# A change to a kernel

A Trainium2 kernel in Tile for eight cores. Each change is traced through the code before it is run; then its result is given, and at the end why.

## The inputs

From the reference program:

~~~python
kernel_name = 'mk_recurrent_d2_jaxref_r4_f5de78'
~~~

The reference program's inputs, by name, type and shape, before any split over the cores:

~~~text
L0_attn_x: bfloat16 [8, 512, 256]
L0_attn_w_qkv: bfloat16 [768, 256]
L0_attn_w_swiglu: bfloat16 [512, 256]
L0_attn_w_out: bfloat16 [256, 256]
L0_ffn_router_w1: bfloat16 [256, 128]
L0_ffn_router_w2: bfloat16 [128, 16]
L0_ffn_w1: bfloat16 [16, 256, 512]
L0_ffn_w2: bfloat16 [16, 256, 512]
L0_ffn_w3: bfloat16 [16, 512, 256]
L1_attn_ln_scale: bfloat16 [256]
L1_attn_ln_bias: bfloat16 [256]
L1_attn_wq: bfloat16 [256, 256]
L1_attn_wk: bfloat16 [256, 256]
L1_attn_wv: bfloat16 [256, 256]
L1_ffn_Wr: bfloat16 [256, 8]
L1_ffn_rb: bfloat16 [8]
L1_ffn_W1: bfloat16 [8, 256, 512]
L1_ffn_W2: bfloat16 [8, 512, 256]
L1_ffn_W3: bfloat16 [8, 256, 512]
L1_ffn_Ws1: bfloat16 [256, 512]
L1_ffn_Ws2: bfloat16 [512, 256]
L1_ffn_Ws3: bfloat16 [256, 512]
~~~

## The kernel

This version passes the check below. Parts that the changes do not touch are left out, as marked.

~~~python
import concourse.bass as bass
import concourse.tile as tile
from concourse import mybir
from concourse.masks import make_identity
BF = mybir.dt.bfloat16
F32 = mybir.dt.float32
I32 = mybir.dt.int32
A = mybir.AluOpType
AF = mybir.ActivationFunctionType
AX = mybir.AxisListType
P = 128
def input_shard_spec():
    return {"L0_attn_x": (("core_a", "core_b", "hbm"), None, None)}
def rev(ap, n):
    pat = [list(s) for s in ap.ap]
    return bass.AP(ap.tensor, ap.offset + (n - 1), [pat[0], [-1, n]])
def kernel(tc, ins, outs):
    nc = tc.nc
    V, S, T, G, SP = nc.vector, nc.scalar, nc.tensor, nc.gpsimd, nc.sync
    out = outs[0]
    ins = {k: v[:] for k, v in ins.items()}
    with tc.sbuf_pool(name="const", bufs=1) as cp, tc.sbuf_pool(name="work", bufs=1) as wp, tc.sbuf_pool(name="we", bufs=8) as wep:
        cur_pool = [wp]
        def W(shape, dt, name):
            return cur_pool[0].tile(shape, dt, name=name, tag=name)
        xt = W([P, 4, 256], BF, "xt")
        for h in range(2):
            SP.dma_start(
# ... lines 29 to 41 stand in the diff
        SP.dma_start(out=wo_r[:], in_=ins["L0_attn_w_out"].rearrange("(j p) d -> p j d", p=P))
        ew = []
        def load_pair(s1_, s2_, s3_):
            ts = []
            for nm, s_, pat in (("w1s", s1_, 0), ("w2s", s2_, 0), ("w3s", s3_, 1)):
                n = s_.shape[0]
                t_ = wep.tile([P, 2, 1024], BF, name=nm, tag=nm)
                if pat == 0:
                    v_ = t_[:, 0:n].rearrange("p e (k f) -> p e k f", k=2)
                else:
                    v_ = t_[:, 0:n].rearrange("p e (k f) -> p e k f", k=4)
                SP.dma_start(out=v_, in_=s_.rearrange("e (k p) f -> p e k f", p=P))
                ts.append(v_)
            return ts
        for q in range(8):
            e = slice(2 * q, 2 * q + 2)
            ew.append(load_pair(ins["L0_ffn_w1"][e], ins["L0_ffn_w2"][e], ins["L0_ffn_w3"][e]))
        wqk = cp.tile([P, 2, 2, 256], BF, name="wqk")
        SP.dma_start(out=wqk[:, 0], in_=ins["L1_attn_wq"].rearrange("(k p) e -> p k e", p=P))
        SP.dma_start(out=wqk[:, 1], in_=ins["L1_attn_wk"].rearrange("(k p) e -> p k e", p=P))
        wv = cp.tile([P, 2, 256], BF, name="wv")
        SP.dma_start(out=wv[:], in_=ins["L1_attn_wv"].rearrange("(k p) e -> p k e", p=P))
        lnT = cp.tile([P, 2, 2], BF, name="lnT")
        with nc.allow_non_contiguous_dma("tiny"):
            SP.dma_start(out=lnT[:, 0], in_=ins["L1_attn_ln_scale"].rearrange("(k p) -> p k", p=P))
            SP.dma_start(out=lnT[:, 1], in_=ins["L1_attn_ln_bias"].rearrange("(k p) -> p k", p=P))
        lnTf = cp.tile([P, 2, 2], F32, name="lnTf")
        G.tensor_copy(lnTf[:], lnT[:])
        lnb = cp.tile([P, 2, 256], BF, name="lnb")
        SP.dma_start(out=lnb[:, 0], in_=ins["L1_attn_ln_scale"].partition_broadcast(P))
        SP.dma_start(out=lnb[:, 1], in_=ins["L1_attn_ln_bias"].partition_broadcast(P))
        rbb = cp.tile([P, 8], BF, name="rbb")
        SP.dma_start(out=rbb[:], in_=ins["L1_ffn_rb"].partition_broadcast(P))
        wr = cp.tile([P, 2, 8], BF, name="wr")
        SP.dma_start(out=wr[:], in_=ins["L1_ffn_Wr"].rearrange("(k p) e -> p k e", p=P))
        sw = load_pair(
            ins["L1_ffn_Ws1"].unsqueeze(0), ins["L1_ffn_Ws3"].unsqueeze(0), ins["L1_ffn_Ws2"].unsqueeze(0)
        )
        e1w = [load_pair(*[ins["L1_ffn_" + n][2 * q : 2 * q + 2] for n in ("W1", "W3", "W2")]) for q in range(4)]
        ident = cp.tile([P, P], BF, name="ident")
        make_identity(nc, ident[:])
        ones = cp.tile([P, P], BF, name="ones")
        V.memset(ones[:], 1.0)
        tri = cp.tile([P, P], BF, name="tri")
# ... lines 86 to 93 stand in the diff
        V.memset(cst[:, 2:3], 1.0)
        hmask = cp.tile([P, 8], F32, name="hmask")
        V.tensor_reduce(hmask[:], ident[:].rearrange("p (h d) -> p h d", d=16), AX.X, A.add)
        mhalf = cp.tile([P, 16], F32, name="mhalf")
        V.memset(mhalf[:], -0.5)
        def rsq(o, i):
            G.tensor_tensor(out=o, in0=i, in1=mhalf[:, 0 : i.shape[-1]], op=A.pow)
        def ln_stats(src, name):
            st = W([P, 4, 6], F32, name + "st")
            mv = W([P, 4, 2], F32, name + "mv")
            for i in range(4):
                V.bn_stats(out=st[:, i], in_=src[:, i])
                V.bn_aggr(out=mv[:, i], in_=st[:, i])
            return mv
        with tc.psum_pool(name="ps0", bufs=8) as pp, tc.sbuf_pool(name="work0", bufs=1) as wp0, tc.sbuf_pool(
            name="rot0", bufs=2
        ) as rp:
# ... lines 111 to 258 stand in the diff
            tm = W([P, 2, 64], BF, "tm")
            V.tensor_copy(tm[:], tmp_[:, 0:2])
            mtm = lambda i: tm[:, i % 2, 32 * (i // 2) : 32 * (i // 2) + 16]
            posp = PS([P, 4, 16])
            for i in range(4):
                for j in range(i):
                    T.matmul(posp[:, i], ones[:], mtm(j), start=j == 0, stop=False)
                T.matmul(posp[:, i], tri[:], mtm(i), start=i == 0, stop=True)
            posm = W([P, 4, 16], BF, "posm")
            V.tensor_tensor(
                posm[:].rearrange("p (h j) e -> p h j e", h=2),
                posp[:].rearrange("p (h j) e -> p h j e", h=2),
                tm[:].rearrange("p j (h e) -> p h j e", h=2)[:, :, :, 0:16],
                A.mult,
            )
            tmp2 = PS([P, 2, 64], BF)
            for j in range(2):
                T.transpose(tmp2[:, j], wg[:, j * 128 : j * 128 + 128], ident[0:64, 0:64])
# ... lines 277 to 404 stand in the diff
            vv1 = W([P, 8], F32, "vv1")
            V.tensor_scalar(vv1[:, 0:4], mv1[:, :, 1], 1e-5, None, A.add)
            V.tensor_scalar(vv1[:, 4:8], mv1[:, :, 1], 1.0 + 1e-6, 1e-11, A.mult, A.add)
            rr1 = W([P, 8], F32, "rr1")
            rsq(rr1[:], vv1[:])
            xn1 = W([P, 4, 256], BF, "xn1")
            zn = W([P, 4, 256], BF, "zn")
            for i in range(4):
                V.tensor_scalar(xn1[:, i], x1[:, i], mv1[:, i, 0:1], rr1[:, i : i + 1], A.subtract, A.mult)
                V.tensor_scalar(zn[:, i], x1[:, i], mv1[:, i, 0:1], rr1[:, 4 + i : 5 + i], A.subtract, A.mult)
            xn2 = W([P, 4, 256], BF, "xn2")
            for i in range(4):
                G.tensor_tensor(xn2[:, i], zn[:, i], lnb[:, 0], A.mult)
                G.tensor_tensor(xn2[:, i], xn2[:, i], lnb[:, 1], A.add)
            onesc = W([P, 1], F32, "onesc")
            V.memset(onesc[:], 1.0)
            x1T = W([P, 2, 512], BF, "x1T")
            x2T = W([P, 2, 512], BF, "x2T")
            qT = W([P, 2, 512], BF, "qT")
            kT = W([P, 2, 512], BF, "kT")
            va = W([P, 4, 16, 32], BF, "va")
            G.memset(va[:], 1.0)
# ... lines 427 to 430 left out
            with tc.psum_pool(name="psc", bufs=2) as pc, tc.psum_pool(name="psf", bufs=3) as pf, tc.psum_pool(
                name="pso", bufs=1
            ) as po:
# ... lines 434 to 436 left out
                for i in range(4):
                    for k in range(2):
                        T.transpose(t[:, k, i], xn1[:, i, k * 128 : k * 128 + 128], ident[:])
                S.copy(x1T[:].rearrange("p k c -> p (k c)"), t[:].rearrange("p k i c -> p (k i c)"))
                t = PF([P, 2, 4, 128], BF)
                for i in range(4):
                    for k in range(2):
                        T.transpose(t[:, k, i], zn[:, i, k * 128 : k * 128 + 128], ident[:])
                for k in range(2):
                    V.tensor_scalar(
# ... lines 447 to 450 left out
                        A.mult,
                        A.add,
# ... lines 453 to 459 left out
                V.tensor_scalar(raw[:], lp[:], 1.0 / 16, None, A.mult)
                V.tensor_tensor(sel[:], raw[:], rbb[:].unsqueeze(1).to_broadcast([P, 4, 8]), A.add)
# ... lines 462 to 465 left out
                V.tensor_tensor(mk1[:], sel[:], v8[:, :, 1:2].to_broadcast([P, 4, 8]), A.is_ge)
                tt = W([P, 4, 8], F32, "tt")
                V.tensor_scalar(tt[:], mk1[:], 1.0, 1e30, A.subtract, A.mult)
                V.tensor_tensor(tt[:], tt[:], raw[:], A.add)
                m1 = W([P, 4], F32, "m1")
                V.tensor_reduce(m1[:], tt[:], AX.X, A.max)
                V.tensor_tensor(tt[:], tt[:], m1[:].unsqueeze(2).to_broadcast([P, 4, 8]), A.subtract)
                p8 = W([P, 4, 8], F32, "p8")
                S.activation(p8[:], tt[:], AF.Exp)
                sm1 = W([P, 4], F32, "sm1")
                V.tensor_reduce(sm1[:], p8[:], AX.X, A.add)
                V.reciprocal(sm1[:], sm1[:])
                V.tensor_tensor(w8[:], p8[:], sm1[:].unsqueeze(2).to_broadcast([P, 4, 8]), A.mult)
                for g in range(2):
                    for dst, a in ((qT, 0), (kT, 1)):
# ... lines 481 to 485 left out
                        if a:
                            V.tensor_copy(dst[:, g], ps[:])
                        else:
                            S.copy(dst[:, g], ps[:])
                    for j in range(8):
                        V.tensor_scalar(qm[:, 8 * g + j], qT[:, g], hmask[:, j : j + 1], None, A.mult)
# ... lines 492 to 505 left out
                T.matmul(cnt[:], ones[:, 0:1], mkb[:].rearrange("p i e -> p (i e)"), start=True, stop=True)
                flg = W([1, 16], F32, "flg")
                V.tensor_reduce(flg[:, 0:8], cnt[:].rearrange("p (i e) -> p e i", e=8), AX.X, A.add)
                qkm = W([P, 4], F32, "qkm")
                V.tensor_reduce(qkm[:, 0:2], qT[:], AX.X, A.max, apply_absolute_value=True)
                V.tensor_reduce(qkm[:, 2:4], kT[:], AX.X, A.max, apply_absolute_value=True)
                V.tensor_tensor(qkm[:, 0:2], qkm[:, 0:2], qkm[:, 2:4], A.mult)
# ... lines 513 to 515 left out
                V.tensor_reduce(flg[:, 8:9], bnd[:].rearrange("p g h -> p (g h)"), AX.X, A.max)
                V.tensor_scalar(flg[:, 8:9], flg[:, 8:9], 60.0 * 16, -1.0, A.is_le, A.mult)
                V.tensor_scalar(flg[:, 8:9], flg[:, 8:9], 1.0, None, A.add)
                flgi = W([1, 16], I32, "flgi")
                V.tensor_copy(flgi[:, 0:9], flg[:, 0:9])
                def group(g):
                    pts = [rp.tile([P, 4, 512], BF, name="pts", tag="pts", bufs=5) for _ in range(4)]
                    for kt in range(4):
                        for hp_ in range(2):
# ... lines 525 to 533 left out
                            S.activation(pts[kt][:, 2 * hp_ : 2 * hp_ + 2], sc[:], AF.Exp, scale=1.0 / 16)
# ... lines 535 to 545 left out
                    os_ = rp.tile([P, 512], BF, name="os", tag="os")
                    V.tensor_copy(os_[:], oT[:])
                    t = PF([P, 4, 4, 32], BF)
                    for i in range(4):
                        T.transpose(
                            t[:, i].rearrange("p h d -> p (h d)"), os_[:, i * 128 : i * 128 + 128], ident[:]
                        )
                    rd = rp.tile([P, 4, 4, 1], F32, name="rd", tag="rd")
                    V.reciprocal(rd[:], t[:, :, :, 16:17])
                    V.tensor_tensor(
                        att[:, :, 64 * g : 64 * g + 64].rearrange("p q (a d) -> p q a d", a=4),
                        t[:, :, :, 0:16],
                        rd[:].to_broadcast([P, 4, 4, 16]),
                        A.mult,
                    )
                def expert(wts, e):
                    f1, f3, f2 = wts
                    hT = rp.tile([P, 4, 512], BF, name="hT1", tag="hT1")
                    for fb in range(4):
                        g = PF([P, 512])
                        u = PF([P, 512])
                        for k in range(2):
                            T.matmul(g[:], f3[:, k, fb * 128 : fb * 128 + 128], x1T[:, k], start=k == 0, stop=k == 1)
                        for k in range(2):
                            T.matmul(u[:], f1[:, k, fb * 128 : fb * 128 + 128], x1T[:, k], start=k == 0, stop=k == 1)
                        th = rp.tile([P, 512], BF, name="th7", tag="th5")
                        if e == 8:
                            S.activation(th[:], g[:], AF.Tanh, scale=0.5)
                            a = rp.tile([P, 512], BF, name="a7", tag="a5")
                            V.scalar_tensor_tensor(a[:], th[:], 1.0, g[:], A.add, A.mult)
                        else:
                            S.activation(th[:], g[:], AF.Silu)
                            a = th
                        V.tensor_tensor(hT[:, fb], a[:], u[:], A.mult)
                    for ii in range(2):
                        y = PF([P, 2, 256])
                        for h in range(2):
                            i = 2 * ii + h
                            for fb in range(4):
                                T.matmul(
                                    y[:, h], hT[:, fb, i * 128 : i * 128 + 128], f2[:, fb], start=fb == 0, stop=fb == 3
                                )
                        for h in range(2):
                            i = 2 * ii + h
                            if e == 8:
                                V.tensor_scalar(yacc[:, i], y[:, h], 0.5, None, A.mult)
                            else:
                                V.scalar_tensor_tensor(
                                    yacc[:, i], y[:, h], w8[:, i, e : e + 1], yacc[:, i], A.mult, A.add
                                )
                def max_attention():
                    with tc.For_i(0, 16, 1) as hh:
                        qh = rp.tile([16, 2, 512], BF, name="qh", tag="qh", bufs=1)
                        for a in range(2):
                            ps = PF([16, 512])
                            for k in range(2):
                                T.matmul(
                                    ps[:], wqk[:, a, k, bass.ds(hh * 16, 16)], x2T[:, k], start=k == 0, stop=k == 1
                                )
                            V.tensor_copy(qh[:, a], ps[:])
                        for i in range(4):
                            ps = PF([P, 512])
                            T.matmul(ps[:], qh[:, 0, i * 128 : i * 128 + 128], qh[:, 1], start=True, stop=True)
                            nm = rp.tile([P, 4], F32, name="nm", tag="nm", bufs=1)
                            V.tensor_reduce(nm[:, 0:1], ps[:], AX.X, A.max)
                            V.tensor_scalar(nm[:, 1:2], nm[:, 0:1], -1.0 / 16, None, A.mult)
                            pr = rp.tile([P, 512], BF, name="pr", tag="pr", bufs=1)
                            S.activation(
                                pr[:], ps[:], AF.Exp, bias=nm[:, 1:2], scale=1.0 / 16, accum_out=nm[:, 2:3]
                            )
                            V.reciprocal(nm[:, 3:4], nm[:, 2:3])
                            t = PF([P, 4, 128], BF)
                            for kt in range(4):
                                T.transpose(t[:, kt], pr[:, kt * 128 : kt * 128 + 128], ident[:])
                            pt = rp.tile([P, 4, 128], BF, name="pt", tag="pt", bufs=1)
                            V.tensor_copy(pt[:], t[:])
                            o = PF([P, 16])
                            for kt in range(4):
                                T.matmul(
                                    o[:], pt[:, kt], va[:, kt, bass.ds(hh, 1), 0:16].rearrange("p h d -> p (h d)"),
                                    start=kt == 0, stop=kt == 3,
                                )
                            V.tensor_scalar(att[:, i, bass.ds(hh * 16, 16)], o[:], nm[:, 3:4], None, A.mult)
# ... lines 629 to 632 left out
                _, fl = nc.values_load_multi_w_load_instructions(flgi[:, 0:9], min_val=0, max_val=512)
# ... lines 634 to 640 left out
            for ii in range(2):
                sl = slice(2 * ii, 2 * ii + 2)
                V.tensor_tensor(s1[:, sl], att[:, sl], xn2[:, sl], A.add)
                th = rp.tile([P, 2, 256], BF, name="th8", tag="th6")
                S.activation(th[:], yacc[:, sl], AF.Silu)
                b = rp.tile([P, 2, 256], BF, name="b8", tag="b6")
                V.tensor_tensor(b[:], th[:], s1[:, sl], A.mult)
                V.tensor_tensor(mine[:, sl], b[:], x1[:, sl], A.add)
            every = qm[:].rearrange("p (r a) c -> p r (a c)", r=8)
            with tc.collective(replica_groups=[list(range(8))], shared_outs=[every], sems=1) as cc_:
                (recv,) = cc_.sems
                cc_.remote_dma_broadcast_einops(
                    every, mine[:].rearrange("p i d -> p (i d)"), remote_sem=recv, repeat="R p f -> S p R f"
# ... lines 654 to 659 left out
~~~

## The check

Each version is built for the chip and then run in the instruction-level simulator with its race detector on. The run must end, and the outputs must be finite and agree with the reference within bounds. A version can fail by a data race, a semaphore race, a deadlock, NaN or inf, wrong values, a read of memory that it has not written, or a refusal by the build. The simulator fills memory that was never written with NaN and refuses most reads of bytes that still belong to an earlier tile. Tile gives a tile its slot at its first write; tiles of one tag take their slots in the order in which the code first writes them, while other ready work may be reordered; a deadlock over slots is found when the kernel is built.

## Change 1, to the kernel above

~~~diff
--- before.py
+++ after.py
@@ -29,13 +29,13 @@
                 out=xt[:, 2 * h : 2 * h + 2],
                 in_=ins["L0_attn_x"][0, 256 * h : 256 * h + 256].rearrange("(i p) d -> p i d", p=P),
             )
+        wq_r = cp.tile([P, 6, 256], BF, name="wq_r")
+        SP.dma_start(out=wq_r[:], in_=ins["L0_attn_w_qkv"].rearrange("(j p) d -> p j d", p=P))
         rw1 = cp.tile([P, 2, 128], BF, name="rw1")
         SP.dma_start(out=rw1[:], in_=ins["L0_ffn_router_w1"].rearrange("(k p) f -> p k f", p=P))
         rw2 = cp.tile([P, 32], BF, name="rw2")
         V.memset(rw2[:], 0.0)
         SP.dma_start(out=rw2[:, 0:16], in_=ins["L0_ffn_router_w2"])
-        wq_r = cp.tile([P, 6, 256], BF, name="wq_r")
-        SP.dma_start(out=wq_r[:], in_=ins["L0_attn_w_qkv"].rearrange("(j p) d -> p j d", p=P))
         wsg_r = cp.tile([P, 4, 256], BF, name="wsg_r")
         SP.dma_start(out=wsg_r[:], in_=ins["L0_attn_w_swiglu"].rearrange("(j p) d -> p j d", p=P))
         wo_r = cp.tile([P, 2, 256], BF, name="wo_r")
@@ -86,8 +86,9 @@
         G.affine_select(
             out=tri[:], in_=ones[:], pattern=[[1, P]], compare_op=A.is_ge, fill=0.0, base=0, channel_multiplier=-1
         )
-        iota1 = cp.tile([P, 1, 64], BF, name="iota1")
-        G.iota(iota1[:, 0, :], pattern=[[1, 64]], base=1, channel_multiplier=0, allow_small_or_imprecise_dtypes=True)
+        iota1 = cp.tile([P, 64, 16], BF, name="iota1")
+        G.iota(iota1[:], pattern=[[1, 64], [0, 16]], base=1, channel_multiplier=0, allow_small_or_imprecise_dtypes=True)
+        S.preload_act_table_set("natural_log_exp_and_others")
         cst = cp.tile([P, 4], F32, name="cst")
         V.memset(cst[:, 0:1], 1e-6)
         V.memset(cst[:, 1:2], 1.1920929e-07)
@@ -111,148 +112,163 @@
             cur_pool[0] = wp0
             def PS(shape, dt=F32):
                 return pp.tile(shape, dt, name="ps", tag="ps")
-            mv = ln_stats(xt, "l0")
-            vv = W([P, 8], F32, "vv")
-            V.tensor_scalar(vv[:, 0:4], mv[:, :, 1], 1e-5, None, A.add)
-            EPS = 1.1920929e-07
-            V.tensor_scalar(vv[:, 4:8], mv[:, :, 1], 1.0 + EPS, EPS * 1e-5, A.mult, A.add)
-            rr = W([P, 8], F32, "rr")
-            rsq(rr[:], vv[:])
-            xn = W([P, 4, 256], BF, "xn")
-            for i in range(4):
-                V.tensor_scalar(xn[:, i], xt[:, i], mv[:, i, 0:1], rr[:, i : i + 1], A.subtract, A.mult)
-            cc = W([P, 4], F32, "cc")
-            V.tensor_tensor(cc[:], rr[:, 0:4], vv[:, 0:4], A.mult)
-            V.tensor_tensor(cc[:], cc[:], rr[:, 4:8], A.mult)
-            xnT = W([P, 2, 512], BF, "xnT")
-            t = PS([P, 2, 4, 128], BF)
-            for i in range(4):
+            with tc.manual_schedule(engines={mybir.EngineType.Activation}):
+                mv = ln_stats(xt, "l0")
+                vv = W([P, 8], F32, "vv")
+                V.tensor_scalar(vv[:, 0:4], mv[:, :, 1], 1e-5, None, A.add)
+                EPS = 1.1920929e-07
+                V.tensor_scalar(vv[:, 4:8], mv[:, :, 1], 1.0 + EPS, EPS * 1e-5, A.mult, A.add)
+                rr = W([P, 8], F32, "rr")
+                lrr = W([P, 8], F32, "lrr")
+                S.activation(lrr[:], vv[:], AF.Ln)
+                S.activation(rr[:], lrr[:], AF.Exp, scale=-0.5)
+                xn = W([P, 4, 256], BF, "xn")
+                for i in range(4):
+                    V.tensor_scalar(xn[:, i], xt[:, i], mv[:, i, 0:1], rr[:, i : i + 1], A.subtract, A.mult)
+                wqT = cp.tile([P, 2, 768], BF, name="wqT")
+                wsgT = cp.tile([P, 2, 512], BF, name="wsgT")
+                woT = cp.tile([P, 2, 256], BF, name="woT")
                 for k in range(2):
-                    T.transpose(t[:, k, i], xn[:, i, k * 128 : k * 128 + 128], ident[:])
-            V.tensor_copy(xnT[:, 0], t[:, 0].rearrange("p i c -> p (i c)"))
-            S.copy(xnT[:, 1], t[:, 1].rearrange("p i c -> p (i c)"))
-            hp = PS([P, 512])
-            for k in range(2):
-                T.matmul(hp[:], rw1[:, k], xnT[:, k], start=k == 0, stop=k == 1)
-            hth = W([P, 512], BF, "hth")
-            S.activation(hth[:], hp[:], AF.Tanh, scale=0.5)
-            hs = W([P, 512], BF, "hs")
-            V.scalar_tensor_tensor(hs[:], hth[:], 1.0, hp[:], A.add, A.mult)
-            lgp = PS([64, 256])
-            for h in range(2):
-                T.matmul(lgp[32 * h : 32 * h + 32], rw2[:], hs[:, h * 256 : h * 256 + 256], start=True, stop=True)
-            lg = W([64, 256], F32, "lg")
-            V.tensor_copy(lg[:], lgp[:])
-            wqT = cp.tile([P, 2, 768], BF, name="wqT")
-            wsgT = cp.tile([P, 2, 512], BF, name="wsgT")
-            woT = cp.tile([P, 2, 256], BF, name="woT")
-            for k in range(2):
-                t = PS([P, 6, 128], BF)
-                for j in range(6):
-                    T.transpose(t[:, j], wq_r[:, j, k * 128 : k * 128 + 128], ident[:])
-                S.copy(wqT[:, k], t[:].rearrange("p j c -> p (j c)"))
-            t = PS([P, 2, 4, 128], BF)
-            for k in range(2):
-                for j in range(4):
-                    T.transpose(t[:, k, j], wsg_r[:, j, k * 128 : k * 128 + 128], ident[:])
-            S.copy(wsgT[:].rearrange("p k c -> p (k c)"), t[:].rearrange("p k j c -> p (k j c)"))
-            t = PS([P, 2, 2, 128], BF)
-            for k in range(2):
-                for j in range(2):
-                    T.transpose(t[:, k, j], wo_r[:, j, k * 128 : k * 128 + 128], ident[:])
-            S.copy(woT[:].rearrange("p k c -> p (k c)"), t[:].rearrange("p k j c -> p (k j c)"))
-            top = W([64, 64], F32, "top")
-            lgw = [W([64, 256], F32, "lgw0"), W([64, 256], F32, "lgw1")]
-            cur = lg
-            for r in range(8):
-                V.max(top[:, 8 * r : 8 * r + 8], cur[:])
-                if r < 7:
-                    nxt = lgw[r % 2]
-                    V.match_replace(nxt[:], top[:, 8 * r : 8 * r + 8], cur[:], -3.0e38)
-                    cur = nxt
-            topB = W([32, 64], F32, "topB")
-            V.tensor_copy(topB[:], top[32:64])
-            sm = W([64, 8], F32, "sm")
-            V.tensor_tensor(sm[0:32, 2:3], top[0:32, 0:1], topB[:, 0:1], A.max)
-            V.tensor_scalar(sm[0:32, 0:1], sm[0:32, 2:3], -0.5, None, A.mult)
-            V.tensor_copy(sm[32:64, 0:1], sm[0:32, 0:1])
-            pe = W([64, 256], F32, "pe")
-            zz = W([64, 2], F32, "zz")
-            S.activation(pe[:], lg[:], AF.Exp, bias=sm[:, 0:1], scale=0.5, accum_out=zz[:, 0:1])
-            mx = W([32, 64], F32, "mx")
-            V.tensor_tensor(mx[:], top[0:32, :], rev(topB[:], 64), A.max)
-            V.tensor_reduce(sm[0:32, 1:2], mx[:], AX.X, A.min)
-            V.tensor_copy(sm[32:64, 1:2], sm[0:32, 1:2])
-            mk = W([64, 256], BF, "mk")
-            V.tensor_scalar(mk[:], lg[:], sm[:, 1:2], None, A.is_ge)
-            pm = W([64, 256], F32, "pm")
-            V.scalar_tensor_tensor(pm[:], lg[:], sm[:, 1:2], pe[:], A.is_ge, A.mult, accum_out=zz[:, 1:2])
-            V.scalar_tensor_tensor(sm[:, 3:4], zz[:, 0:1], 1e-9, zz[:, 1:2], A.mult, A.add)
-            V.tensor_copy(sm[0:32, 4:5], sm[32:64, 3:4])
-            V.tensor_tensor(sm[0:32, 5:6], sm[0:32, 3:4], sm[0:32, 4:5], A.add)
-            V.reciprocal(sm[0:32, 6:7], sm[0:32, 5:6])
-            V.tensor_copy(sm[32:64, 6:7], sm[0:32, 6:7])
-            wg = W([64, 256], BF, "wg")
-            V.tensor_scalar(wg[:], pm[:], sm[:, 6:7], None, A.mult)
-            wkv = W([P, 4, 512], BF, "wkv")
-            eq = W([P, 4, 256], F32, "eq")
-            vs = W([P, 4, 256], BF, "vs")
-            ssq = W([P, 8], F32, "ssq")
-            lsq = W([P, 8], F32, "lsq")
-            rqk = W([P, 8], F32, "rqk")
-            c2 = W([P, 4], F32, "c2")
-            G.tensor_tensor(c2[:], cc[:], cc[:], A.mult)
-            G.tensor_scalar(c2[:], c2[:], 1.0 / 256, None, A.mult)
-            ncc = W([P, 4, 2], F32, "ncc")
-            G.tensor_scalar(ncc[:, :, 0], cc[:], -1.0, None, A.mult)
-            G.tensor_copy(ncc[:, :, 1], cc[:])
-            junk = W([P, 256], BF, "junk")
-            for i in range(4):
-                qk = PS([P, 2, 256])
-                vps = PS([P, 256])
+                    t = PS([P, 6, 128], BF)
+                    for j in range(6):
+                        T.transpose(t[:, j], wq_r[:, j, k * 128 : k * 128 + 128], ident[:])
+                    S.copy(wqT[:, k], t[:].rearrange("p j c -> p (j c)"))
+                cc = W([P, 4], F32, "cc")
+                V.tensor_tensor(cc[:], rr[:, 0:4], vv[:, 0:4], A.mult)
+                V.tensor_tensor(cc[:], cc[:], rr[:, 4:8], A.mult)
+                xnT = W([P, 2, 512], BF, "xnT")
+                t = PS([P, 2, 4, 128], BF)
+                for i in range(4):
+                    for k in range(2):
+                        T.transpose(t[:, k, i], xn[:, i, k * 128 : k * 128 + 128], ident[:])
+                V.tensor_copy(xnT[:, 0], t[:, 0].rearrange("p i c -> p (i c)"))
+                S.copy(xnT[:, 1], t[:, 1].rearrange("p i c -> p (i c)"))
+                hp = PS([P, 512])
                 for k in range(2):
-                    T.matmul(
-                        qk[:].rearrange("p a c -> p (a c)"),
-                        xnT[:, k, i * 128 : i * 128 + 128],
-                        wqT[:, k, 0:512],
-                        start=k == 0,
-                        stop=k == 1,
-                    )
+                    T.matmul(hp[:], rw1[:, k], xnT[:, k], start=k == 0, stop=k == 1)
+                hth = W([P, 512], BF, "hth")
+                S.activation(hth[:], hp[:], AF.Tanh, scale=0.5)
+                hs = W([P, 512], BF, "hs")
+                V.scalar_tensor_tensor(hs[:], hth[:], 1.0, hp[:], A.add, A.mult)
+                lgp = PS([64, 256])
+                for h in range(2):
+                    T.matmul(lgp[32 * h : 32 * h + 32], rw2[:], hs[:, h * 256 : h * 256 + 256], start=True, stop=True)
+                S.preload_act_table_set("natural_log_exp_and_others")
+                lg = W([64, 256], F32, "lg")
+                V.tensor_copy(lg[:], lgp[:])
+                wkv = W([P, 4, 512], BF, "wkv")
+                eq = W([P, 4, 256], F32, "eq")
+                vs = W([P, 4, 256], BF, "vs")
+                ssq = W([P, 4, 2], F32, "ssq")
+                lsq = W([P, 4, 2], F32, "lsq")
+                rqk = W([P, 4, 2], F32, "rqk")
+                c2 = W([P, 4, 2], F32, "c2")
+                ncc = W([P, 4, 2], F32, "ncc")
+                G.tensor_scalar(ncc[:, :, 0], cc[:], -1.0, None, A.mult)
+                G.tensor_copy(ncc[:, :, 1], cc[:])
+                G.tensor_tensor(c2[:], ncc[:], ncc[:], A.mult)
+                G.tensor_scalar(c2[:], c2[:], 1.0 / 256, None, A.mult)
+                junk = W([P, 256], BF, "junk")
+                qks = []
+                for ii in range(2):
+                    vps = PS([P, 2, 256])
+                    for h in range(2):
+                        i = 2 * ii + h
+                        qk = PS([P, 2, 256])
+                        qks.append(qk)
+                        for k in range(2):
+                            T.matmul(
+                                qk[:].rearrange("p a c -> p (a c)"),
+                                xnT[:, k, i * 128 : i * 128 + 128],
+                                wqT[:, k, 0:512],
+                                start=k == 0,
+                                stop=k == 1,
+                            )
+                        for k in range(2):
+                            T.matmul(
+                                vps[:, h],
+                                xnT[:, k, i * 128 : i * 128 + 128],
+                                wqT[:, k, 512:768],
+                                start=k == 0,
+                                stop=k == 1,
+                            )
+                        for a in range(2):
+                            S.activation(junk[:], qk[:, a], AF.Square, accum_out=ssq[:, i, a : a + 1])
+                    for h in range(2):
+                        i = 2 * ii + h
+                        S.activation(vs[:, i], vps[:, h], AF.Copy, scale=cc[:, i : i + 1])
+                G.tensor_tensor(ssq[:], ssq[:], c2[:], A.mult)
+                S.activation(lsq[:], ssq[:], AF.Ln, bias=cst[:, 1:2])
+                S.activation(rqk[:], lsq[:], AF.Exp, scale=-0.5)
+                G.tensor_tensor(rqk[:], rqk[:], ncc[:], A.mult)
+                for i in range(4):
+                    S.activation(wkv[:, i, 0:256], qks[i][:, 1], AF.Exp, scale=rqk[:, i, 1:2])
+                    G.tensor_tensor(wkv[:, i, 256:512], vs[:, i], wkv[:, i, 0:256], A.mult)
+                for i in range(4):
+                    S.activation(eq[:, i], qks[i][:, 0], AF.Exp, scale=rqk[:, i, 0:1])
+                top = W([64, 64], F32, "top")
+                lgw = [W([64, 256], F32, "lgw0"), W([64, 256], F32, "lgw1")]
+                cur = lg
+                for r in range(8):
+                    V.max(top[:, 8 * r : 8 * r + 8], cur[:])
+                    if r < 7:
+                        nxt = lgw[r % 2]
+                        V.match_replace(nxt[:], top[:, 8 * r : 8 * r + 8], cur[:], -3.0e38)
+                        cur = nxt
+                topB = W([32, 64], F32, "topB")
+                V.tensor_copy(topB[:], top[32:64])
+                sm = W([64, 8], F32, "sm")
+                V.tensor_tensor(sm[0:32, 2:3], top[0:32, 0:1], topB[:, 0:1], A.max)
+                V.tensor_scalar(sm[0:32, 0:1], sm[0:32, 2:3], -0.5, None, A.mult)
+                V.tensor_copy(sm[32:64, 0:1], sm[0:32, 0:1])
+                pe = W([64, 256], F32, "pe")
+                zz = W([64, 2], F32, "zz")
+                S.activation(pe[:], lg[:], AF.Exp, bias=sm[:, 0:1], scale=0.5, accum_out=zz[:, 0:1])
+                mx = W([32, 64], F32, "mx")
+                V.tensor_tensor(mx[:], top[0:32, :], rev(topB[:], 64), A.max)
+                V.tensor_reduce(sm[0:32, 1:2], mx[:], AX.X, A.min)
+                V.tensor_copy(sm[32:64, 1:2], sm[0:32, 1:2])
+                mk = W([64, 256], BF, "mk")
+                V.tensor_scalar(mk[:], lg[:], sm[:, 1:2], None, A.is_ge)
+                pm = W([64, 256], F32, "pm")
+                V.scalar_tensor_tensor(pm[:], lg[:], sm[:, 1:2], pe[:], A.is_ge, A.mult, accum_out=zz[:, 1:2])
+                V.scalar_tensor_tensor(sm[:, 3:4], zz[:, 0:1], 1e-9, zz[:, 1:2], A.mult, A.add)
+                V.tensor_copy(sm[0:32, 4:5], sm[32:64, 3:4])
+                V.tensor_tensor(sm[0:32, 5:6], sm[0:32, 3:4], sm[0:32, 4:5], A.add)
+                V.reciprocal(sm[0:32, 6:7], sm[0:32, 5:6])
+                V.tensor_copy(sm[32:64, 6:7], sm[0:32, 6:7])
+                wg = W([64, 256], BF, "wg")
+                V.tensor_scalar(wg[:], pm[:], sm[:, 6:7], None, A.mult)
+                t = PS([P, 2, 4, 128], BF)
                 for k in range(2):
-                    T.matmul(
-                        vps[:], xnT[:, k, i * 128 : i * 128 + 128], wqT[:, k, 512:768], start=k == 0, stop=k == 1
-                    )
-                for a in range(2):
-                    S.activation(junk[:], qk[:, a], AF.Square, accum_out=ssq[:, 2 * i + a : 2 * i + a + 1])
-                S.activation(
-                    lsq[:, 2 * i : 2 * i + 2],
-                    ssq[:, 2 * i : 2 * i + 2],
-                    AF.Ln,
-                    scale=c2[:, i : i + 1],
-                    bias=cst[:, 1:2],
-                )
-                S.activation(rqk[:, 2 * i : 2 * i + 2], lsq[:, 2 * i : 2 * i + 2], AF.Exp, scale=-0.5)
-                G.tensor_tensor(rqk[:, 2 * i : 2 * i + 2], rqk[:, 2 * i : 2 * i + 2], ncc[:, i], A.mult)
-                S.activation(vs[:, i], vps[:], AF.Copy, scale=cc[:, i : i + 1])
-                S.activation(wkv[:, i, 0:256], qk[:, 1], AF.Exp, scale=rqk[:, 2 * i + 1 : 2 * i + 2])
-                S.activation(eq[:, i], qk[:, 0], AF.Exp, scale=rqk[:, 2 * i : 2 * i + 1])
-                G.tensor_tensor(wkv[:, i, 256:512], vs[:, i], wkv[:, i, 0:256], A.mult)
-            lnq = eq
-            S.activation(lnq[:], eq[:], AF.Ln, bias=cst[:, 2:3])
-            yy = W([P, 4, 256], BF, "yy")
-            for i in range(4):
-                cs = PS([P, 2, 256])
-                for j in range(i):
-                    T.matmul(cs[:].rearrange("p a c -> p (a c)"), ones[:], wkv[:, j], start=j == 0, stop=False)
-                T.matmul(cs[:].rearrange("p a c -> p (a c)"), tri[:], wkv[:, i], start=i == 0, stop=True)
-                den = rp.tile([P, 256], F32, name="den", tag="den")
-                S.activation(den[:], cs[:, 0], AF.Ln, bias=cst[:, 0:1])
-                kvs = rp.tile([P, 256], BF, name="kvs", tag="kvs")
-                S.copy(kvs[:], cs[:, 1])
-                G.tensor_tensor(den[:], den[:], lnq[:, i], A.add)
-                y1 = rp.tile([P, 256], BF, name="y1", tag="y1")
-                S.activation(y1[:], den[:], AF.Exp, scale=-1.0)
-                G.tensor_tensor(yy[:, i], kvs[:], y1[:], A.mult)
+                    for j in range(4):
+                        T.transpose(t[:, k, j], wsg_r[:, j, k * 128 : k * 128 + 128], ident[:])
+                S.copy(wsgT[:].rearrange("p k c -> p (k c)"), t[:].rearrange("p k j c -> p (k j c)"))
+                t = PS([P, 2, 2, 128], BF)
+                for k in range(2):
+                    for j in range(2):
+                        T.transpose(t[:, k, j], wo_r[:, j, k * 128 : k * 128 + 128], ident[:])
+                S.copy(woT[:].rearrange("p k c -> p (k c)"), t[:].rearrange("p k j c -> p (k j c)"))
+                lnq = eq
+                S.activation(lnq[:], eq[:], AF.Ln, bias=cst[:, 2:3])
+                yy = W([P, 4, 256], BF, "yy")
+                dens = []
+                for i in range(4):
+                    cs = PS([P, 2, 256])
+                    for j in range(i):
+                        T.matmul(cs[:].rearrange("p a c -> p (a c)"), ones[:], wkv[:, j], start=j == 0, stop=False)
+                    T.matmul(cs[:].rearrange("p a c -> p (a c)"), tri[:], wkv[:, i], start=i == 0, stop=True)
+                    den = rp.tile([P, 256], F32, name="den", tag="den", bufs=4)
+                    S.activation(den[:], cs[:, 0], AF.Ln, bias=cst[:, 0:1])
+                    kvs = rp.tile([P, 256], BF, name="kvs", tag="kvs", bufs=4)
+                    S.copy(kvs[:], cs[:, 1])
+                    G.tensor_tensor(den[:], den[:], lnq[:, i], A.add)
+                    dens.append((den, kvs))
+                for i in range(4):
+                    den, kvs = dens[i]
+                    y1 = rp.tile([P, 256], BF, name="y1", tag="y1")
+                    S.activation(y1[:], den[:], AF.Exp, scale=-1.0)
+                    G.tensor_tensor(yy[:, i], kvs[:], y1[:], A.mult)
             tmp_ = PS([P, 4, 64], BF)
             for j in range(2):
                 T.transpose(tmp_[:, j], mk[:, j * 128 : j * 128 + 128], ident[0:64, 0:64])
@@ -277,128 +293,152 @@
             tw = W([P, 2, 64], BF, "tw")
             V.tensor_copy(tw[:], tmp2[:])
             wtm = lambda i: tw[:, i % 2, 32 * (i // 2) : 32 * (i // 2) + 16]
-            Sel = W([P, 4, 16, 64], BF, "Sel")
+            SelT = W([P, 4, 64, 16], BF, "Sel")
             for i in range(4):
                 V.tensor_tensor(
-                    Sel[:, i],
-                    iota1[:].to_broadcast([P, 16, 64]),
-                    posm[:, i].unsqueeze(2).to_broadcast([P, 16, 64]),
+                    SelT[:, i],
+                    iota1[:],
+                    posm[:, i].unsqueeze(1).to_broadcast([P, 64, 16]),
                     A.is_equal,
                 )
-            xeT = W([P, 2, 1024], BF, "xeT")
-            for hf in range(2):
-                for k in range(2):
+            Sel = SelT[:].rearrange("p i j e -> p i e j")
+            with tc.manual_schedule(engines={mybir.EngineType.Activation, mybir.EngineType.PE}):
+                yT = W([P, 2, 512], BF, "yT")
+                t = PS([P, 2, 4, 128], BF)
+                for i in range(4):
+                    for k in range(2):
+                        T.transpose(t[:, k, i], yy[:, i, k * 128 : k * 128 + 128], ident[:])
+                S.copy(yT[:].rearrange("p k c -> p (k c)"), t[:].rearrange("p k i c -> p (k i c)"))
+                xeT = W([P, 2, 1024], BF, "xeT")
+                for hf in range(2):
+                    for k in range(2):
+                        g = PS([P, 512])
+                        for i in range(4):
+                            T.matmul(
+                                g[:].rearrange("p (e j) -> p e j", e=8),
+                                xn[:, i, k * 128 : k * 128 + 128],
+                                Sel[:, i, 8 * hf : 8 * hf + 8],
+                                start=i == 0,
+                                stop=i == 3,
+                            )
+                        if k == 0:
+                            V.tensor_copy(xeT[:, k, hf * 512 : hf * 512 + 512], g[:])
+                        else:
+                            S.copy(xeT[:, k, hf * 512 : hf * 512 + 512], g[:])
+                zT = W([P, 2, 512], BF, "zT")
+                for fb in range(2):
+                    u = PS([P, 512])
                     g = PS([P, 512])
+                    for k in range(2):
+                        T.matmul(g[:], wsgT[:, k, 256 + fb * 128 : 384 + fb * 128], yT[:, k], start=k == 0, stop=k == 1)
+                    for k in range(2):
+                        T.matmul(u[:], wsgT[:, k, fb * 128 : fb * 128 + 128], yT[:, k], start=k == 0, stop=k == 1)
+                    th = rp.tile([P, 512], BF, name="th5", tag="th5")
+                    S.activation(th[:], g[:], AF.Silu)
+                    V.tensor_tensor(zT[:, fb], th[:], u[:], A.mult)
+                s0 = W([P, 4, 256], BF, "s0")
+                for ii in range(2):
+                    o = PS([P, 2, 256])
+                    for h in range(2):
+                        i = 2 * ii + h
+                        for k in range(2):
+                            T.matmul(o[:, h], zT[:, k, i * 128 : i * 128 + 128], woT[:, k], start=k == 0, stop=k == 1)
+                    V.tensor_tensor(s0[:, 2 * ii : 2 * ii + 2], o[:], xn[:, 2 * ii : 2 * ii + 2], A.add)
+                Yw = W([P, 8, 256], BF, "Yw")
+                hhs = [None] * 8
+                def GU(q):
+                    w1s, w2s, w3s = ew[q]
+                    g = PS([P, 512])
+                    u = PS([P, 512])
+                    for dst, ws in ((g, w1s), (u, w2s)):
+                        for k in range(2):
+                            for eo in range(2):
+                                e = 2 * q + eo
+                                T.matmul(
+                                    dst[64 * eo : 64 * eo + 64],
+                                    xeT[:, k, e * 64 : e * 64 + 64],
+                                    ws[:, eo, k],
+                                    start=k == 0,
+                                    stop=k == 1,
+                                )
+                    sg = rp.tile([P, 512], BF, name="sg0", tag="sg0")
+                    S.activation(sg[:], g[:], AF.Silu)
+                    hh = rp.tile([P, 512], BF, name="hh0", tag="hh0")
+                    V.tensor_tensor(hh[:], sg[:], u[:], A.mult)
+                    hhs[q] = hh
+                def TR(q):
+                    t = PS([P, 4, 128], BF)
+                    for fb in range(4):
+                        T.transpose(t[:, fb], hhs[q][:, fb * 128 : fb * 128 + 128], ident[:])
+                    hT = rp.tile([P, 4, 128], BF, name="hT0", tag="hT0")
+                    V.tensor_copy(hT[:], t[:])
+                    hhs[q] = hT
+                def YY(q):
+                    w3s = ew[q][2]
+                    hT = hhs[q]
+                    y = PS([P, 256])
+                    for fb in range(4):
+                        for eo in range(2):
+                            T.matmul(
+                                y[64 * eo : 64 * eo + 64],
+                                hT[:, fb, 64 * eo : 64 * eo + 64],
+                                w3s[:, eo, fb],
+                                start=fb == 0,
+                                stop=fb == 3,
+                            )
+                    S.activation(Yw[:, q], y[:], AF.Copy, scale=wsl[:, q : q + 1])
+                def CB(q):
                     for i in range(4):
                         T.matmul(
-                            g[:],
-                            xn[:, i, k * 128 : k * 128 + 128],
-                            Sel[:, i, 8 * hf : 8 * hf + 8].rearrange("p e j -> p (e j)"),
+                            cmb[i // 2][:, i % 2],
+                            ST[:, q, i],
+                            Yw[:, q],
+                            start=q == 0 and i % 2 == 0,
+                            stop=q == 7 and i % 2 == 1,
+                        )
+                GU(0)
+                GU(1)
+                wsp = PS([P, 8, 2])
+                for q in range(8):
+                    for i in range(4):
+                        T.matmul(
+                            wsp[:, q],
+                            Sel[:, i, 2 * q : 2 * q + 2],
+                            wtm(i)[:, 2 * q : 2 * q + 2],
                             start=i == 0,
                             stop=i == 3,
                         )
-                    if k == 0:
-                        V.tensor_copy(xeT[:, k, hf * 512 : hf * 512 + 512], g[:])
-                    else:
-                        S.copy(xeT[:, k, hf * 512 : hf * 512 + 512], g[:])
-            yT = W([P, 2, 512], BF, "yT")
-            t = PS([P, 2, 4, 128], BF)
-            for i in range(4):
-                for k in range(2):
-                    T.transpose(t[:, k, i], yy[:, i, k * 128 : k * 128 + 128], ident[:])
-            S.copy(yT[:].rearrange("p k c -> p (k c)"), t[:].rearrange("p k i c -> p (k i c)"))
-            zT = W([P, 2, 512], BF, "zT")
-            for fb in range(2):
-                u = PS([P, 512])
-                g = PS([P, 512])
-                for k in range(2):
-                    T.matmul(g[:], wsgT[:, k, 256 + fb * 128 : 384 + fb * 128], yT[:, k], start=k == 0, stop=k == 1)
-                for k in range(2):
-                    T.matmul(u[:], wsgT[:, k, fb * 128 : fb * 128 + 128], yT[:, k], start=k == 0, stop=k == 1)
-                th = rp.tile([P, 512], BF, name="th5", tag="th5")
-                S.activation(th[:], g[:], AF.Silu)
-                V.tensor_tensor(zT[:, fb], th[:], u[:], A.mult)
-            s0 = W([P, 4, 256], BF, "s0")
-            for ii in range(2):
-                o = PS([P, 2, 256])
-                for h in range(2):
-                    i = 2 * ii + h
-                    for k in range(2):
-                        T.matmul(o[:, h], zT[:, k, i * 128 : i * 128 + 128], woT[:, k], start=k == 0, stop=k == 1)
-                V.tensor_tensor(s0[:, 2 * ii : 2 * ii + 2], o[:], xn[:, 2 * ii : 2 * ii + 2], A.add)
-            wsp = PS([P, 8, 2])
-            for q in range(8):
-                for i in range(4):
-                    T.matmul(
-                        wsp[:, q],
-                        Sel[:, i, 2 * q : 2 * q + 2].rearrange("p e j -> p (e j)"),
-                        wtm(i)[:, 2 * q : 2 * q + 2],
-                        start=i == 0,
-                        stop=i == 3,
-                    )
-            wsl = W([P, 8], F32, "wsl")
-            V.tensor_copy(wsl[0:64], wsp[0:64, :, 0])
-            V.tensor_copy(wsl[64:128], wsp[64:128, :, 1])
-            ST = W([P, 8, 4, 128], BF, "ST")
-            for qq in range(4):
-                t = PS([P, 2, 4, 128], BF)
-                for q in range(2):
-                    for i in range(4):
-                        T.transpose(
-                            t[:, q, i],
-                            Sel[:, i, 4 * qq + 2 * q : 4 * qq + 2 * q + 2].rearrange("p e j -> p (e j)"),
-                            ident[:],
-                        )
-                if qq % 2:
-                    S.copy(ST[:, 2 * qq : 2 * qq + 2], t[:])
-                else:
+                wsl = W([P, 8], F32, "wsl")
+                V.tensor_copy(wsl[0:64], wsp[0:64, :, 0])
+                V.tensor_copy(wsl[64:128], wsp[64:128, :, 1])
+                ST = W([P, 8, 4, 128], BF, "ST")
+                for qq in range(4):
+                    t = PS([P, 2, 4, 128], BF)
+                    for q in range(2):
+                        for i in range(4):
+                            T.transpose(
+                                t[:, q, i],
+                                Sel[:, i, 4 * qq + 2 * q : 4 * qq + 2 * q + 2],
+                                ident[:],
+                            )
                     V.tensor_copy(ST[:, 2 * qq : 2 * qq + 2], t[:])
-            Yw = W([P, 8, 256], BF, "Yw")
-            cmb = [PS([P, 2, 256]) for _ in range(2)]
-            for q in range(8):
-                w1s, w2s, w3s = ew[q]
-                g = PS([P, 512])
-                u = PS([P, 512])
-                for dst, ws in ((g, w1s), (u, w2s)):
-                    for k in range(2):
-                        for eo in range(2):
-                            e = 2 * q + eo
-                            T.matmul(
-                                dst[64 * eo : 64 * eo + 64],
-                                xeT[:, k, e * 64 : e * 64 + 64],
-                                ws[:, eo, k],
-                                start=k == 0,
-                                stop=k == 1,
-                            )
-                sg = rp.tile([P, 512], BF, name="sg0", tag="sg0")
-                S.activation(sg[:], g[:], AF.Silu)
-                hh = rp.tile([P, 512], BF, name="hh0", tag="hh0")
-                V.tensor_tensor(hh[:], sg[:], u[:], A.mult)
-                t = PS([P, 4, 128], BF)
-                for fb in range(4):
-                    T.transpose(t[:, fb], hh[:, fb * 128 : fb * 128 + 128], ident[:])
-                hT = rp.tile([P, 4, 128], BF, name="hT0", tag="hT0")
-                V.tensor_copy(hT[:], t[:])
-                y = PS([P, 256])
-                for fb in range(4):
-                    for eo in range(2):
-                        T.matmul(
-                            y[64 * eo : 64 * eo + 64],
-                            hT[:, fb, 64 * eo : 64 * eo + 64],
-                            w3s[:, eo, fb],
-                            start=fb == 0,
-                            stop=fb == 3,
-                        )
-                S.activation(Yw[:, q], y[:], AF.Copy, scale=wsl[:, q : q + 1])
-                for i in range(4):
-                    T.matmul(cmb[i // 2][:, i % 2], ST[:, q, i], Yw[:, q], start=q == 0 and i % 2 == 0, stop=q == 7 and i % 2 == 1)
-            x1 = wp.tile([P, 4, 256], F32, name="x1")
-            for ii in range(2):
-                th = rp.tile([P, 2, 256], BF, name="th6", tag="th6")
-                S.activation(th[:], cmb[ii][:], AF.Silu)
-                b = rp.tile([P, 2, 256], BF, name="b6", tag="b6")
-                V.tensor_tensor(b[:], th[:], s0[:, 2 * ii : 2 * ii + 2], A.mult)
-                V.tensor_tensor(x1[:, 2 * ii : 2 * ii + 2], b[:], xt[:, 2 * ii : 2 * ii + 2], A.add)
+                TR(0)
+                cmb = [PS([P, 2, 256]) for _ in range(2)]
+                YY(0)
+                for q in range(2, 9):
+                    if q < 8:
+                        GU(q)
+                    TR(q - 1)
+                    CB(q - 2)
+                    YY(q - 1)
+                CB(7)
+                x1 = wp.tile([P, 4, 256], F32, name="x1")
+                for ii in range(2):
+                    th = rp.tile([P, 2, 256], BF, name="th6", tag="th6")
+                    S.activation(th[:], cmb[ii][:], AF.Silu)
+                    b = rp.tile([P, 2, 256], BF, name="b6", tag="b6")
+                    V.tensor_tensor(b[:], th[:], s0[:, 2 * ii : 2 * ii + 2], A.mult)
+                    V.tensor_tensor(x1[:, 2 * ii : 2 * ii + 2], b[:], xt[:, 2 * ii : 2 * ii + 2], A.add)
         with tc.sbuf_pool(name="work1", bufs=1) as wp1, tc.sbuf_pool(name="rot1", bufs=2) as rp:
             cur_pool[0] = wp1
             mv1 = ln_stats(x1, "l1")
~~~

### Trace

1. Hunks in order.
   - Loads: `wq_r` now loads before `rw1` and `rw2`.
   - Constants: `iota1` grows from [P,1,64] to [P,64,16] BF, with an activation-table preload after it.
   - Layer 0 front: goes under `manual_schedule` for Activation. `rsq` becomes Ln plus Exp through the new `lrr`; weight transposes move; `ssq`, `lsq`, `rqk`, `c2` become [P,4,2]; four `qk` banks stay live; `vps` holds two tiles' halves; `den` and `kvs` get bufs=4.
   - Layer 0 back: `SelT` has layout (i j e), read through the view `Sel`. Activation and PE are both in written order. The expert loop is split into GU, TR, YY and CB.

2. Loads. `wq_r` is written by the same SP DMA under the same name; its readers are the `wqT` transposes. The later `sw` and `e1w` loads still wait for `we` slots behind loads that need nothing from them. `ew[0]` is last read by `YY(0)`, which does not depend on `sw`. The move closes.

3. Does `iota1` hold the right values? The pattern `[[1, 64], [0, 16]]` with base 1 gives j+1 repeated over e. `posm[:, i].unsqueeze(1).to_broadcast([P, 64, 16])` repeats posm over j. So SelT[i,j,e] is 1 where posm[i,e]=j+1, and the view `p i j e -> p i e j` is the old Sel. Values 1 to 64 are exact in bf16.

4. `rr` is now exp(-0.5·ln(vv)). The input `vv` is positive: var+1e-5, and var·(1+EPS)+EPS·1e-5, about 1.2e-12 at least. All eight columns are written before `lrr`. The Trainium skill reports an exp error up to 165 ULP in fp32, far below bf16 rounding. `cc` reads `rr` and `vv` as before. `rsq` and `mhalf` remain for layer 1.

5. Normalisation. `ncc` is (-cc, cc), written on both columns before `c2 = ncc*ncc/256`. Formerly Ln took scale `c2` on ssq; now `G.tensor_tensor(ssq, ssq, c2)` precedes Ln with the same bias. Each `ssq[:, i, a : a + 1]` is written by a Square with `accum_out`, i=0..3, a=0..1, so all eight precede the multiply. `rqk[:, i, 1:2]` scales `qks[i][:, 1]` and column 0 scales `[:, 0]`, as the flat indices 2i+1 and 2i did. GpSimd touches only SBUF here.

6. PSUM slots in block 1. First writes run: two wqT tiles, xnT tile, hp, lgp, then qk0, vps0, qk1, qk2, vps1, qk3 (qk0 precedes vps0 although vps is created first). Is there a cycle over eight slots? By qk3 the most that must be held is four qk, plus vps, which are freed by Copy activations. hp is freed by `hs` and lgp by `lg`; neither needs a later bank. Activation order is Squares of 0 and 1, vs 0 and 1, Squares of 2 and 3, vs 2 and 3, Ln, Exp, wkv, eq. The first trip needs qk0, vps0, qk1 only, so no activation waits on a bank that a later activation must free. The wsg, wo and cs tiles come after and find four slots even with all qk live.

7. Shared bank in vps. `vps[:, 0]` and `vps[:, 1]` lie in one 2 KiB bank, each with start at k=0. h=0 runs both its k before h=1 starts, so h=1's clear meets a finished group; the Trainium skill says start clears bits, not data. PE is not manual here. Could h=1's start slip between h=0's two matmuls? The two share a tile and bank, whose accesses Tile tracks, and TensorE works in queue order. ACT reads vps only after both halves are written.

8. Does `pe` stall ACT for ever? It needs sm, which needs top, lg and lgp, all before it and independent of later activations. `wsgT` and `woT` copies follow `pe`; they only feed block 2. `eq` becomes `lnq` in place after all four eq exps.

9. Rotation. Four `den` and four `kvs` are alive together, bufs=4 each, one slot apiece; y1 (bufs 2) is freed by the yy multiply on GpSimd. With two slots the split loop would have stalled ACT, but four suffice.

10. Block 2 PE order: yT transposes (need yy), xeT matmuls (need SelT), zT, s0, GU(0), GU(1), wsp, ST, TR(0), YY(0), then the loop. tmp_, posp and tmp2 lie outside and before. The yT tile follows tmp2's first write in tag order, and nothing in posp needs yT. No cycle is visible.

11. Expert loop. q=2: GU(2), TR(1), CB(0), YY(1). Middle, q=5: GU(5), TR(4), CB(3), YY(4). Last, q=8: TR(7), CB(6), YY(7), then CB(7). Each q is handled once. `hh0` has two slots: hh(2) takes hh(0)'s, freed by TR(0), earlier on PE. hh(3) needs TR(1), in trip 2 before GU(3). hT(2) needs hT(0)'s slot, freed by YY(0). hT(q-1) is written on VectorE before YY reads `hhs`, and CB(q-2) precedes YY(q-1) with Yw(q-2) already issued to ACT.

12. Banks in the loop: cmb0 and cmb1 are first written in CB(0), after YY(0)'s y and GU(2). They hold two of eight; the other six rotate over g, u, t, y. g and u are freed by Silu and the multiply, y by the Yw copy, none needing later PE work beyond the hh slots of step 11. ACT order Silu(2), Yw(1), Silu(3), Yw(2) matches PE order.

13. CB flags: start only for q=0 and even i. i=0 clears the bank; i=1 finds clear bits and overwrites. Later q accumulate. PE is in written order, so clear precedes use. GU and YY open groups on partitions 0-63 and 64-127, different quadrants, so their starts are independent.

14. Operands. Sel slices are now [P,8,64] or [P,2,64] with steps 1 (e) and 16 (j), passed without merging, because e and j cannot merge. The moving read yields e outer, j inner, matching `g[:].rearrange("p (e j) -> p e j", e=8)`; N=512, one bank. As stationary operand it gives 128 columns ordered e·64+j, as `wsp` and ST expect. Partitions come from dim 0, steps stay inside the row, so hardware allows it. Whether the builder takes a 3-D `in_` against the 2-D output `t[:, q, i]` no printed line decides.

15. Space. Phase 0 in bytes: const 19960, work about 6144, we 98304, work0 57688, rot0 19456; total 201552, against about 212,800 usable. It fits. Phase 1 gains only 1920 bytes in const through `iota1`, but lines 427 to 430 and others defining its tiles are left out, so that total cannot be formed.

16. Name checks: `wsl`, `ST` and `cmb` are bound before YY(0) or CB(0) run, though after the functions are defined; late binding serves. The table preload takes no tile. wqT, wsgT and woT are each fully written before their reads.

17. Weighing. No race, cycle, stale read or value change follows from the printed lines. The riskiest new access is the unmerged strided Sel as stationary and transposed operand, with order matched by step 14. The residual doubt is a refusal there or in phase 1's space. The forecast is a pass.

Verdict before the run: it passes the check (chance of passing: 75 in 100).

### Result

The version was refused by the build.

~~~text
AssertionError: matmul: the stationary operand (lhsT) lowers to [[4096, 128], [1, 2], [16, 64]], which must be a [K, M] pattern with exactly one free dimension (got 3 dims including the partition dim); slice or rearrange lhsT so its free dims merge (the compiler back end: "RHS AP can only have one free dimension")
~~~

## Why change 1 failed

Another version passed the same check. Against the failing version (the hunks that bear on the fault; 2 others are left out):

~~~diff
--- before.py
+++ after.py
@@ -293,15 +293,15 @@
             tw = W([P, 2, 64], BF, "tw")
             V.tensor_copy(tw[:], tmp2[:])
             wtm = lambda i: tw[:, i % 2, 32 * (i // 2) : 32 * (i // 2) + 16]
-            SelT = W([P, 4, 64, 16], BF, "Sel")
-            for i in range(4):
-                V.tensor_tensor(
-                    SelT[:, i],
-                    iota1[:],
-                    posm[:, i].unsqueeze(1).to_broadcast([P, 64, 16]),
-                    A.is_equal,
-                )
-            Sel = SelT[:].rearrange("p i j e -> p i e j")
+            Sel = W([P, 4, 16, 64], BF, "Sel")
+            for hf in range(2):
+                for i in range(4):
+                    V.tensor_tensor(
+                        Sel[:, i, 8 * hf : 8 * hf + 8],
+                        iota1[:].to_broadcast([P, 8, 64]),
+                        posm[:, i, 8 * hf : 8 * hf + 8].unsqueeze(2).to_broadcast([P, 8, 64]),
+                        A.is_equal,
+                    )
             with tc.manual_schedule(engines={mybir.EngineType.Activation, mybir.EngineType.PE}):
                 yT = W([P, 2, 512], BF, "yT")
                 t = PS([P, 2, 4, 128], BF)
@@ -403,7 +403,7 @@
                     for i in range(4):
                         T.matmul(
                             wsp[:, q],
-                            Sel[:, i, 2 * q : 2 * q + 2],
+                            Sel[:, i, 2 * q : 2 * q + 2].rearrange("p e j -> p (e j)"),
                             wtm(i)[:, 2 * q : 2 * q + 2],
                             start=i == 0,
                             stop=i == 3,
@@ -418,7 +418,7 @@
                         for i in range(4):
                             T.transpose(
                                 t[:, q, i],
-                                Sel[:, i, 4 * qq + 2 * q : 4 * qq + 2 * q + 2],
+                                Sel[:, i, 4 * qq + 2 * q : 4 * qq + 2 * q + 2].rearrange("p e j -> p (e j)"),
                                 ident[:],
                             )
                     V.tensor_copy(ST[:, 2 * qq : 2 * qq + 2], t[:])
~~~

The rule comes from the message: the stationary operand must be "a [K, M] pattern with exactly one free dimension". Change 1 stores the selection as `SelT = W([P, 4, 64, 16], BF, "Sel")` and reads it through `SelT[:].rearrange("p i j e -> p i e j")`. One partition row is 4·64·16 = 4096 elements; in the view e steps 1 and j steps 16. A slice of two experts is therefore [[4096, 128], [1, 2], [16, 64]], the printed pattern. Merging e and j would need the step of e to equal 64·16 = 1024; it is 1.

Two places make that slice. `T.matmul(wsp[:, q], Sel[:, i, 2 * q : 2 * q + 2], ...)` passes it as lhsT, and it is the likely site, since the message says "matmul" and names no line. The `T.transpose(t[:, q, i], Sel[:, i, 4 * qq + 2 * q : 4 * qq + 2 * q + 2], ident[:])` calls read slices of the same shape later in the code. The moving use in the `xeT` matmuls is not named by the message.

The repair restores `Sel = W([P, 4, 16, 64], BF, "Sel")`, where e steps 64 and j steps 1, so `.rearrange("p e j -> p (e j)")` gives one dimension of step 1 and count 128. That cures the layout itself.

On a chip. The build refuses this version, so no program exists and nothing reaches a chip.

The trace in hindsight. Step 14 reached the exact operand and worked out its steps, "1 (e) and 16 (j)", noting that they cannot merge. It then ruled "so hardware allows it" from the partition rule alone. That inference was unsupported.

The step also left the wrong question open, the transpose's 3-D `in_` against its 2-D output, and never asked it of the `wsp` matmul's stationary operand. The removed lines gave the hint: both reads formerly carried `.rearrange("p e j -> p (e j)")`, while the printed weights, such as `tri[:]`, `rw2[:]` and `xn[:, i, k * 128 : k * 128 + 128]`, each have one free dimension.

Step 17 did name this operand as a residual refusal risk, yet ranked it below a pass. The byte totals of step 15 recount correctly. Step 7 leaned in part on Tile tracking the shared bank; for two TensorE accesses Tile adds nothing beyond queue order, so only the issue order keeps the two `vps` groups apart, and this played no part in the refusal.

To carry over. When a change transposes a tile's layout and drops a merging rearrange, write each matmul's lhsT as step and count pairs: outside `perf_mode=DoubleRow`, its free dimensions must merge into one, and legality of the partition dimension does not settle that.
